# A change to a kernel

A Trainium2 kernel in raw Bass. Each change is traced through the code before it is run; then its result is given, and at the end why.

## The inputs

From the reference program:

~~~python
kernel_name = 'mk_seq_preln_d1_jaxref_r4_f6ece6'
~~~

The reference program's inputs, by name, type and shape:

~~~text
L0_attn_x: float32 [2, 2048, 256]
L0_attn_W1q: float32 [256, 256]
L0_attn_b1q: float32 [256]
L0_attn_W2q: float32 [256, 256]
L0_attn_b2q: float32 [256]
L0_attn_W1k: float32 [256, 256]
L0_attn_b1k: float32 [256]
L0_attn_W2k: float32 [256, 256]
L0_attn_b2k: float32 [256]
L0_attn_W1v: float32 [256, 256]
L0_attn_b1v: float32 [256]
L0_attn_W2v: float32 [256, 256]
L0_attn_b2v: float32 [256]
L0_attn_ln_w: float32 [256]
L0_attn_ln_b: float32 [256]
L0_ffn_tile_sigs: float32 [8, 32]
L0_ffn_W: float32 [8, 256, 256]
L0_ffn_b: float32 [8, 256]
~~~

## The kernel

This version passes the check below. Parts that the changes do not touch are left out, as marked.

~~~python
from contextlib import ExitStack
import concourse.bass as bass
from concourse import mybir
F32 = mybir.dt.float32
F32R = mybir.dt.float32r
I32 = mybir.dt.int32
ALU = mybir.AluOpType
ACT = mybir.ActivationFunctionType
AX_X = mybir.AxisListType.X
P = 128
NB = 2
T = 2048
# ... lines 13 to 15 left out
CH = GT // P
PER = T // GT
STEPS = NB * PER
LAST = STEPS - 1
NT = 8
# ... lines 21 to 43 left out
def mk_seq_kernel(nc, x, w1, w2, bias_cols, rows3, sigs2, ffn_w, ffn_b, pe, out):
# ... lines 45 to 48 left out
    with ExitStack() as ctx:
# ... lines 50 to 106 left out
        ring = [ps(f"ring{i}") for i in range(3)]
        sc_ps = ps("sc_ps")
        o_ps = [ps(f"o_ps{i}") for i in range(2)]
        s_ps = ps("s_ps")
        w_ps = ps("w_ps")
# ... lines 112 to 148 left out
        q_lo = sem("q_lo")
        eye_set = sem("eye_set")
        k_hi = sem("k_hi")
        k_lo = sem("k_lo")
# ... lines 153 to 155 left out
        ktok_hi = sem("ktok_hi")
        ktok_lo = sem("ktok_lo")
        scores = sem("scores")
        sc_mask = sem("sc_mask")
# ... lines 160 to 226 left out
        past = sb("past", [P, CLASSES * NT])
        passed = sb("passed", [P, 1])
        classes = sb("classes", [P, 1])
        column = sb("column", [P, 1], I32)
        tile_i = sb("tile_i", [1, SLOTS], I32)
        slot_i = sb("slot_i", [P, NB, NJ], I32)
        in_h32 = h32[:, :, :].rearrange("p m n -> p (m n)")
        attention = ExitStack()
        hT = attention.enter_context(nc.sbuf_tensor("hT", [P, 6, 2, GT], F32R))
        peT = hT[0:2 * DP, 4:6].rearrange("p m a n -> p (m a n)")
        attention.close()
        H_ROWS = 6 * GT // ROW
        T_ROWS = 12 * GT // ROW
        ALL_ROWS = H_ROWS + T_ROWS
        REUSED = SLOTS - ALL_ROWS
        in_hT = sb("slot_rows", [P, T_ROWS, ROW])
        def row_buf(n):
            i = n % ALL_ROWS
            if i < H_ROWS:
                return in_h32[:, i * ROW:i * ROW + ROW]
            return in_hT[:, i - H_ROWS]
        LOADS = 8
        PAIRS = (SLOTS - AMID) // 2
        assert AMID + 2 * PAIRS == SLOTS
        def t_bank(n):
            return sc_ps if n < AHEAD else ring[1]
        def pair_t(m):
            return [ring[0], sc_ps, ring[1]][m % 3]
        Y_BANKS = 5
        def pair_y(m):
            return [ring[2], w_ps, o_ps[1], s_ps, o_ps[0]][m % Y_BANKS]
        def pair_xb(m, a):
            if m % XB < 2:
                return xnT[:, m % XB].rearrange("p k n -> p (k n)")[:, a * GT:a * GT + GT]
            return xb_all[:, m % XB * 2 - 4:m % XB * 2 - 2].rearrange("p r a n -> p (r a n)")[:, a * GT:a * GT + GT]
        def pair_rows(m):
            i = (AMID + 2 * m) % ALL_ROWS
            if i + 2 <= H_ROWS:
                return in_h32[:, i * ROW:i * ROW + 2 * ROW].rearrange("p (b d) -> p b d", b=2)
# ... lines 266 to 272 stand in the diff
            return [q_eye[:, k, j:CH, 0, :], q_low[:, k, j:CH, :]]
        off_at = [0, 3 * P, 5 * P]
        sc_off = ktok[:, :, :, :].rearrange("p a c d -> p a (c d)")
        sc_bank = [sc_ps[:, 0:4 * P], ring[2][:, 0:3 * P], ring[0][:, 0:2 * P], ring[0][:, 2 * P:3 * P]]
        last_o = [o_ps[0], o_ps[1], s_ps, o_ps[0]]
        def dense_rows(e):
            return xres[LAST % XR][:, CH - DENSE + e, :]
        rconst = sem("rconst")
        tiles_in = sem("tiles_in")
        rv = sem("rv")
        rp = sem("rp")
        tile_less = sem("tile_less")
        tile_set = sem("tile_set")
        ones_set = sem("ones_set")
        wf_t = sem("wf_t")
        wf_hi = sem("wf_hi")
        wf_lo = sem("wf_lo")
        slot_in = [sem(f"slot_in{i}") for i in range(LOADS)]
        xnb_done = sem("xnb_done")
        xb_t = sem("xb_t")
        xb_hi = sem("xb_hi")
        xb_lo = sem("xb_lo")
        y_ps = sem("y_ps")
        y_done = sem("y_done")
        sent = [sem(f"sent{i}") for i in range(2)]
        dense_ps = sem("dense_ps")
        dense_done = sem("dense_done")
        dense_sent = sem("dense_sent")
        gate_dve = sem("gate_dve")
        block = ctx.enter_context(nc.Block())
        def alone(eng, gate):
            eng.sem_inc(gate, 1)
        def cols(c):
            return slice(c * P, (c + 1) * P)
        def splits_before(s, c):
            return SPLITS * (s // PER) + CH * (s % PER) + c
        def has_state(s, c):
            return s % PER > 0 or c > 0
        def tiles_turned(s):
            return min(s, 3) + max(0, min(s - 3, 1)) * 2 + max(0, s - 4)
# ... lines 313 to 381 left out
        def _(te):
# ... lines 383 to 387 left out
                                         stop=stop and k == n - 1 and i == 2, skip_group_check=check)
                return last
            def wpair(m, k, n0, n1):
                return [w_sp[:, m, a, k, n0:n1] for a in range(2)]
            def kept_busy(n):
                for i in range(n):
                    te.matmul(ring[2][:, :], warm_r[:, 0:P], warm_r[:, :], start=True, stop=True)
            def first_transposes():
                te.wait_ge(xn_half, 1)
                for k in range(KC):
                    for c in range(2):
                        te.transpose(ring[k][:, cols(c)], xn[:, c, cols(k)], ident[:, :])
                kept_busy(WARM[1])
                te.wait_ge(xn_done, 1)
                for k in range(KC):
                    for c in range(2, CH):
                        last = te.transpose(ring[k][:, cols(c)], xn[:, c, cols(k)], ident[:, :])
                    last.then_inc(fill, 1)
            def front_transposes(s):
                te.wait_ge(xn_done, s + 1)
                te.wait_ge(v_sum, 2 * s)
                for k in range(KC):
                    for c in range(CH):
                        last = te.transpose(ring[k][:, cols(c)], xn[:, c, cols(k)], ident[:, :])
                    last.then_inc(fill, 1)
            tiles = []
            def tile_number():
                n = len(tiles)
                if n < SLOTS:
                    if n == 0:
                        te.wait_ge(tiles_in, 16)
                    tiles.append(te.value_load(tile_i[0:1, n:n + 1], min_val=0, max_val=(NT - 1) * C))
            def bank_free(s, m):
                te.wait_ge(h_lo_dve, PARTS * s + m + 1)
            def front_h(s, ms, first):
                for m in ms:
                    if 4 <= s < 8:
                        tile_number()
                        tile_number()
# ... lines 427 to 433 stand in the diff
                        te.wait_ge(w_lo, m // 2)
                    for k in range(KC):
                        if m == 0:
                            te.wait_ge(xnT_lo, 2 * s + 1 + k)
                        last = mm3(ring[(2 + m) % 3][:, :], [wpair(m // 2, k, m % 2 * P, m % 2 * P + P)],
                                   [[xnT[:, a, k, :] for a in range(2)]], start=k == 0, stop=k == KC - 1)
                    last.then_inc(fill, 1)
            def rests_made(s, which):
                te.wait_ge(h_lo_dve, PARTS * s + 2 * which + 2)
            def front_qk(s, which, first):
                rests_made(s, which)
                if first:
                    te.wait_ge(w_lo, 3 + which)
                for j in (2 * which, 2 * which + 1):
                    if j < 3:
                        bank_free(s, 3 + j)
                    else:
                        te.wait_ge(q_lo, 2 * s + 1)
                    mm3(ring[(8 + j) % 3][:, :], [wpair(3 + which, k, j % 2 * P, j % 2 * P + P) for k in range(KC)],
                        [[hT[:, 2 * which + k, a, :] for a in range(2)] for k in range(KC)]).then_inc(fill, 1)
            def front_v(s, first):
                rests_made(s, 2)
                if first:
                    te.wait_ge(w_lo, 5)
                for j in range(2):
                    if j == 0:
                        te.wait_ge(q_lo, 2 * s + 2)
                    else:
                        te.wait_ge(k_lo, 2 * s + 1)
                    for c in (2 * j, 2 * j + 1):
                        last = mm3(ring[j][:, c % 2 * C:c % 2 * C + C],
# ... lines 465 to 478 stand in the diff
                    both = kept[c][:, :].rearrange("p (a n) -> p a n", a=2)
                    for k in range(KC):
                        wide = both[:, :, 0:P] if k else kept[c][:, 0:2 * P].rearrange("p (a n) -> p a n", a=2)
                        k_hi_c, k_lo_c = [kT[:, a, k, cols(c)] for a in range(2)]
                        te.matmul(wide, k_hi_c, q_eye[:, k, c], start=k == 0, stop=False, skip_group_check=True)
                        te.matmul(o, k_hi_c, q_low[:, k, c, :], start=False, stop=False, skip_group_check=True)
                        last = te.matmul(wide, k_lo_c, q_eye[:, k, c], start=False, stop=k == KC - 1,
                                         skip_group_check=True)
                    last.then_inc(scores, 1)
            def back_chunk(s, c):
                back_state(s, c)
                back_scores(s, c)
            def back_state(s, c):
                i = CH * s + c
                if i >= 2:
                    te.wait_ge(o_sq, i - 1)
                o = o_ps[c % 2][:, 0:C]
                seen = has_state(s, c)
                if seen:
                    te.wait_ge(s_lo, splits_before(s, c))
                    mm3(o, [q_chunk(k, c) for k in range(KC)],
                        [[state[:, a, k * C:k * C + C] for a in range(2)] for k in range(KC)], stop=False)
                if c == 0:
                    te.wait_ge(v_lo, 2 * s + 2)
                vs = [vtok[:, a, c, :] for a in range(2)]
                if not seen:
                    te.wait_ge(zeroed, s // PER + 1)
                if state_kept(s, c):
                    te.wait_ge(ktok_lo, CH * s + c + 1)
                    for k in range(KC):
                        last = mm3(s_ps[:, k * C:k * C + C], [[ktok[:, a, c, cols(k)] for a in range(2)]], [vs],
                                   start=False, check=True)
                    last.then_inc(s_ready, 1)
            def back_scores(s, c):
                if c == 0:
# ... lines 514 to 520 stand in the diff
                for k in range(KC):
                    for o in range(KC):
                        last = te.transpose(w_ps[:, k * C + o * P:k * C + o * P + P],
                                            tile_stage[t % 2][:, o, cols(k)], ident[:, :])
                last.then_inc(wf_t, 1)
            def route_scores():
                te.wait_ge(rv, SIGNED)
                te.wait_ge(table_in, 16)
                for j in range(NJ):
                    last = te.matmul(sc_ps[:, j * NT:j * NT + NT], peT[:, cols(j)], sgn_r[:, :],
                                     start=True, stop=True)
                last.then_inc(rp, 1)
            def route_counts():
                te.wait_ge(rv, MATCHED)
                te.wait_ge(rconst, 5)
                oh = onehot[:, :, :].rearrange("p t j -> p (t j)")
                te.matmul(sc_ps[:, 128:256], lower[:, :], oh, start=True, stop=True)
                te.matmul(sc_ps[:, 256:384], ones[:, :], oh, start=True, stop=True).then_inc(rp, 1)
            te.wait_ge(warm_set, 1)
            kept_busy(WARM[0])
            te.wait_ge(consts, 2)
            first_transposes()
            kept_busy(WARM[2])
            front_h(0, range(4), True)
            route_scores()
            front_h(0, (4, 5), True)
            front_qk(0, 0, True)
            front_qk(0, 1, True)
# ... lines 549 to 555 stand in the diff
                if i < Y_BANKS:
                    te.wait_ge(y_done, AMID + PAIRS + i - Y_BANKS + 1)
                else:
                    te.wait_ge(dense_done, 2 * (i - Y_BANKS + 1))
                mm3(pair_y(PAIRS + i)[:, :], [[pair_xb(PAIRS, a)[:, cols(2 * e + k)] for a in range(2)] for k in range(KC)],
                    [[wf[:, a, k, 2 * g * C:2 * g * C + 2 * C] for a in range(2)] for k in range(KC)]
                    ).then_inc(dense_ps, 1)
            def last_scores(j):
                if j == 0:
                    te.wait_ge(q_lo, 2 * STEPS)
                    te.wait_ge(k_lo, 2 * STEPS)
                    te.wait_ge(sc_lo, LAST)
                    te.wait_ge(xb_lo, AHEAD)
                elif j == 2:
                    te.wait_ge(v_sum, 2 * STEPS - 1)
                last = mm3(sc_bank[j].rearrange("p (c n) -> p c n", n=P),
                           [[kT[:, a, k, cols(j)] for a in range(2)] for k in range(KC)],
                           [q_from(k, j) for k in range(KC)])
                if j != 2:
                    last.then_inc(scores, 1)
            def last_state(c):
                if c == 0:
                    te.wait_ge(s_lo, splits_before(LAST, 0))
                i = CH * LAST + c
                if c < 2:
                    te.wait_ge(o_sq, i - 1)
                elif c == 3:
                    te.wait_ge(o_cen, i - 2)
                mm3(last_o[c][:, 0:C], [q_chunk(k, c) for k in range(KC)],
                    [[state[:, a, k * C:k * C + C] for a in range(2)] for k in range(KC)], stop=False)
            def last_out(c):
                if c == 0:
                    te.wait_ge(v_lo, 2 * STEPS)
                    te.wait_ge(off_lo, 3)
                    te.wait_ge(sc_lo, STEPS)
                pairs = []
                for j in range(c):
                    at = off_at[j] + (c - j - 1) * P
                    pairs.append([sc_off[:, a, at:at + P] for a in range(2)])
# ... lines 595 to 606 left out
                    te.wait_ge(xb_lo, n)
                for k in range(KC):
                    last = te.transpose(t_bank(n)[:, cols(k)], xn[:, n % CH, cols(k)], ident[:, :])
                last.then_inc(xb_t, 1)
            def slot_products(n):
                te.wait_ge(xb_lo, n + 1)
                if n == 0:
                    te.wait_ge(wf_lo, NT)
                else:
                    te.wait_ge(y_done, n)
                mm3(w_ps[:, 0:C], [[xb_all[:, n % XB, a, cols(k)] for a in range(2)] for k in range(KC)],
                    [[wf[:, a, k, bass.ds(tiles[n], C)] for a in range(2)] for k in range(KC)]).then_inc(y_ps, 1)
            def pair_transposes(m):
                te.wait_ge(xnb_done, AMID + 2 * m + 2)
                if m == 0:
                    te.wait_ge(off_lo, 3)
                    te.wait_ge(diagonal, CH - 1)
                elif m == 2:
                    te.wait_ge(xb_lo, AMID)
                elif m > 2:
                    te.wait_ge(xb_lo, AMID + m - 2)
                for i in range(4):
                    last = te.transpose(pair_t(m)[:, cols(i)], xn[:, (AMID + 2 * m + i // 2) % CH, cols(i % 2)], ident[:, :])
                last.then_inc(xb_t, 1)
            def pair_products(m):
                te.wait_ge(xb_lo, AMID + m + 1)
                if m == 0:
                    te.wait_ge(off_lo, 3)
                    te.wait_ge(diagonal, CH - 1)
                elif m == 1:
                    te.wait_ge(y_done, AMID)
                elif m < Y_BANKS:
                    te.wait_ge(o_cen, CH * STEPS)
                else:
                    te.wait_ge(y_done, AMID + m - Y_BANKS + 1)
                for h in range(2):
                    t = tiles[AMID + 2 * m + h]
                    last = mm3(pair_y(m)[:, h * C:h * C + C],
                               [[pair_xb(m, a)[:, cols(2 * h + k)] for a in range(2)] for k in range(KC)],
# ... lines 646 to 652 stand in the diff
                front_h(s + 1, (1,), False)
# ... lines 654 to 678 stand in the diff
            back_chunk(s, 1)
            front_h(LAST, (2, 3), False)
            slot_products(0)
            slot_transposes(1)
            back_chunk(s, 2)
            front_h(LAST, (4,), False)
            slot_products(1)
            slot_transposes(2)
            front_h(LAST, (5,), False)
            back_chunk(s, 3)
            slot_products(2)
            slot_transposes(3)
            front_qk(LAST, 0, False)
            slot_products(3)
            slot_transposes(4)
            front_qk(LAST, 1, False)
            slot_products(4)
            slot_transposes(5)
            front_v(LAST, False)
            slot_products(5)
            last_scores(0)
            slot_transposes(6)
            last_scores(1)
            last_scores(2)
            last_scores(3)
            last_state(0)
            last_state(1)
            slot_products(6)
            slot_transposes(7)
            last_out(0)
            last_out(1)
            last_state(2)
            slot_products(7)
            slot_transposes(8)
            last_out(2)
            last_state(3)
            slot_products(8)
            last_out(3)
            pair_transposes(0)
# ... lines 718 to 726 left out
        def _(act):
# ... lines 728 to 731 left out
            def xnT_rounded(s):
                for k in range(KC):
                    act.wait_ge(fill, FILLS * s + 1 + k)
                    nc.scalar.copy(xnT[:, 0, k, :], ring[k][:, :]).then_inc(xnT_hi, 1)
            def hidden(s, m):
                act.wait_ge(fill, FILLS * s + 3 + m)
                full = ring[(2 + m) % 3][:, :]
                nc.scalar.activation(full, ring[(2 + m) % 3][:, :], ACT.Gelu,
# ... lines 740 to 742 left out
            def q_rounded(s, j):
# ... lines 744 to 746 left out
                nc.scalar.activation(q_eye[:, j, :, 0, :], ring[(8 + j) % 3][:, :].rearrange("p (c n) -> p c n", c=CH),
                                     ACT.Identity,
                                     bias=b2c[:, Q, j:j + 1]).then_inc(q_hi, 1)
            def k_rounded(s, j):
                act.wait_ge(fill, FILLS * s + 11 + j)
                nc.scalar.activation(kT[:, 0, j, :], ring[(10 + j) % 3][:, :], ACT.Identity,
# ... lines 753 to 756 left out
            def scores_rounded(s):
                if s < LAST:
                    act.wait_ge(sc_mask, CH * s + CH)
# ... lines 760 to 762 left out
            def ktok_rounded(s, c):
                act.wait_ge(scores, CH * s + c + 1)
                nc.scalar.copy(ktok[:, 0, c, :], kept[c][:, P:P + C]).then_inc(ktok_hi, 1)
# ... lines 766 to 770 left out
                i = CH * s + c
                act.wait_ge(o_cen, i + 1)
                if s:
                    act.wait_ge(o_sq, i + 1 - CH)
                    act.wait_ge(var2, s)
                nc.scalar.activation(o_junk[:, c, :], o_ps[c % 2][:, 0:C], ACT.Square, accum_out=sq2[:, c:c + 1]
                                     ).then_inc(o_sq, 1)
            def lead_norm(s, cs):
                if cs[0] == 0:
                    act.wait_ge(shift1, s)
                    act.wait_ge(fill, FILLS * (s - 1) + 2)
                for c in cs:
                    last = nc.scalar.activation(xn[:, c, :], xt[s % 2][:, c, :], ACT.Identity, bias=sh1[:, c:c + 1],
                                                scale=rs1[:, c:c + 1])
                if cs[-1] == CH - 1:
                    last.then_inc(xn_done, 1)
            def tile_rounded(t):
                act.wait_ge(wf_t, t + 1)
                nc.scalar.copy(wf[:, 0, :, t * C:t * C + C], w_ps[:, :].rearrange("p (k n) -> p k n", k=KC)
                               ).then_inc(wf_hi, 1)
            act.wait_ge(w_in[0], 16)
            nc.scalar.copy(w_sp[:, 0, 0, :, :], w_stage[:, 0, :, :]).then_inc(w1q_hi, 1)
            xnT_rounded(0)
            act.wait_ge(cols_in, 16)
            for m in range(6):
                if m == 4:
                    act.wait_ge(rp, 1)
                hidden(0, m)
            act.wait_ge(blank_set, 2)
            act.dma_start(sorted_rows.rearrange("(n p) d -> p n d", p=P),
                          blank[:, :].unsqueeze(1).broadcast_to([P, SLOTS, ROW])).then_inc(blank_in, 16)
            q_rounded(0, 0)
            lead_norm(1, (0,))
            q_rounded(0, 1)
            lead_norm(1, (1,))
            k_rounded(0, 0)
            lead_norm(1, (2,))
            k_rounded(0, 1)
            lead_norm(1, (3,))
# ... lines 810 to 816 stand in the diff
                    act.wait_ge(slot_in[n % LOADS], 16 * (n // LOADS) + 16)
                else:
                    act.wait_ge(shift3, STEPS + 1)
                if n >= AMID + CH:
                    act.wait_ge(xb_t, AMID + (n - CH - AMID) // 2 + 1)
                elif n >= CH:
                    act.wait_ge(xb_t, n - CH + 1)
                else:
                    act.wait_ge(fill, FILLS * LAST + 2)
                r = row_buf(n) if n < SLOTS else dense_rows(n - SLOTS)
                nc.scalar.activation(xn[:, n % CH, 0:C - 1], r[:, 0:C - 1], ACT.Identity, bias=r[:, SHIFT:SHIFT + 1],
                                     scale=r[:, RSTD:RSTD + 1]).then_inc(xnb_done, 1)
            def pair_norm(m):
                slot_norm(AMID + 2 * m)
                slot_norm(AMID + 2 * m + 1)
            def pair_rounded(m):
                act.wait_ge(xb_t, AMID + m + 1)
                if m < 2:
                    act.wait_ge(fill, FILLS * LAST + 8)
                elif m < XB:
                    act.wait_ge(y_ps, AMID)
                else:
                    act.wait_ge(y_ps, AMID + m - XB + 1)
                nc.scalar.copy(pair_xb(m, 0), pair_t(m)[:, :]).then_inc(xb_hi, 1)
            def slot_rounded(n):
                act.wait_ge(xb_t, n + 1)
                if n == 0:
                    act.wait_ge(res_done, STEPS)
                if n >= XB:
                    act.wait_ge(y_ps, n - XB + 1)
                nc.scalar.copy(xb_all[:, n % XB, 0, :], t_bank(n)[:, 0:C]).then_inc(xb_hi, 1)
            def last_rounded(j):
                act.wait_ge(diagonal, j + 1)
# ... lines 850 to 856 stand in the diff
                hidden(s + 1, 1)
                out_squared(s, 0)
                state_rounded(s, 1)
                hidden(s + 1, 2)
                hidden(s + 1, 3)
                out_squared(s, 1)
                state_rounded(s, 2)
                if s == 3:
                    tile_rounded(3)
                elif s > 3:
                    tile_rounded(s + 1)
                else:
                    tile_rounded(s)
                hidden(s + 1, 4)
                lead_norm(s + 2, (0,))
                hidden(s + 1, 5)
                if s == 3:
                    tile_rounded(4)
                out_squared(s, 2)
                out_squared(s, 3)
                q_rounded(s + 1, 0)
                state_rounded(s, 3)
                q_rounded(s + 1, 1)
                lead_norm(s + 2, (1,))
                k_rounded(s + 1, 0)
                lead_norm(s + 2, (2,))
                k_rounded(s + 1, 1)
                lead_norm(s + 2, (3,))
# ... lines 885 to 894 stand in the diff
            slot_norm(0)
            tile_rounded(NT - 1)
            hidden(LAST, 1)
            out_squared(s, 0)
            slot_rounded(0)
            state_rounded(s, 1)
            slot_norm(1)
            hidden(LAST, 2)
            hidden(LAST, 3)
            out_squared(s, 1)
            slot_rounded(1)
            state_rounded(s, 2)
            slot_norm(2)
            hidden(LAST, 4)
            slot_rounded(2)
            slot_norm(3)
            hidden(LAST, 5)
            out_squared(s, 2)
            out_squared(s, 3)
            slot_rounded(3)
            slot_norm(4)
            q_rounded(LAST, 0)
            state_rounded(s, 3)
            slot_norm(5)
            q_rounded(LAST, 1)
            slot_rounded(4)
            slot_norm(6)
            k_rounded(LAST, 0)
            k_rounded(LAST, 1)
            slot_rounded(5)
            slot_norm(7)
            v_rounded(LAST, 0)
            v_rounded(LAST, 1)
            last_rounded(0)
            slot_rounded(6)
            last_rounded(1)
            slot_norm(8)
            last_rounded(2)
            slot_norm(9)
# ... lines 934 to 944 left out
        def _(dve):
# ... lines 946 to 975 left out
            def xnT_rest(s):
                for k in range(KC):
                    dve.wait_ge(xnT_hi, 2 * s + 1 + k)
                    nc.vector.tensor_tensor(xnT[:, 1, k, :], ring[k][:, :], xnT[:, 0, k, :].bitcast(F32),
                                            ALU.subtract).then_inc(xnT_lo, 1)
            def h_rest(s, m):
                dve.wait_ge(h_hi, 6 * s + m + 1)
                nc.vector.tensor_tensor(hT[:, m, 1, :], ring[(2 + m) % 3][:, :], hT[:, m, 0, :].bitcast(F32),
                                        ALU.subtract).then_inc(h_lo_dve, 1)
            def q_rest(s, js=(0, 1)):
                for j in js:
                    dve.wait_ge(q_hi, 2 * s + 1 + j)
                    nc.vector.scalar_tensor_tensor(out=q_low[:, j], in0=ring[(8 + j) % 3][:, :].rearrange("p (c n) -> p c n", c=CH),
                                                   scalar=b2c[:, Q, j:j + 1], in1=q_eye[:, j, :, 0, :].bitcast(F32),
                                                   op0=ALU.add, op1=ALU.subtract).then_inc(q_lo, 1)
            def k_rest(s, j):
                dve.wait_ge(k_hi, 2 * s + 1 + j)
                nc.vector.scalar_tensor_tensor(out=kT[:, 1, j, :], in0=ring[(10 + j) % 3][:, :],
                                               scalar=b2c[:, K, j:j + 1], in1=kT[:, 0, j, :].bitcast(F32),
                                               op0=ALU.add, op1=ALU.subtract).then_inc(k_lo, 1)
            def chunk_rest(s, c):
                dve.wait_ge(ktok_hi, CH * s + c + 1)
                nc.vector.tensor_tensor(ktok[:, 1, c, :], kept[c][:, P:P + C], ktok[:, 0, c, :].bitcast(F32),
                                        ALU.subtract).then_inc(ktok_lo, 1)
                nc.vector.tensor_tensor(sc32[:, cols(c)], kept[c][:, 0:P], tril[:, :], ALU.mult).then_inc(sc_mask, 1)
            def v_biased(s, j):
                dve.wait_ge(fill, FILLS * s + 13 + j)
                nc.vector.tensor_tensor(v32[:, 2 * j:2 * j + 2, :], ring[j][:, :].rearrange("p (c d) -> p c d", c=2),
# ... lines 1004 to 1033 left out
            def x1_final(s, cs):
                if cs[0] == 0 or s == LAST:
                    dve.wait_ge(o_cen, CH * s + (CH if s < LAST else cs[-1] + 1))
                    dve.wait_ge(rstd2, s + 1 + (s == LAST) * (cs[0] // 2))
                    dve.wait_ge(res_done, s + 1)
                for c in cs:
# ... lines 1040 to 1042 left out
            def x1_stats(s, cs):
                dve.wait_ge(x1_made, CH * s + cs[-1] + 1)
                for c in cs:
                    last = nc.vector.bn_stats(st3[:, c, :], xres[s % XR][:, c, 0:C])
                last.then_inc(stat3, 1)
            def x1_var(s, cs):
                part = s + 1 + (s == LAST) * (cs[0] // 2)
                these = slice(cs[0], cs[-1] + 1)
# ... lines 1051 to 1054 left out
                for c in cs:
# ... lines 1056 to 1061 left out
            def tile_rest(t):
                dve.wait_ge(wf_hi, t + 1)
                nc.vector.tensor_tensor(wf[:, 1, :, t * C:t * C + C], w_ps[:, :].rearrange("p (k n) -> p k n", k=KC),
                                        wf[:, 0, :, t * C:t * C + C].bitcast(F32), ALU.subtract).then_inc(wf_lo, 1)
# ... lines 1066 to 1081 left out
            def route_argmax():
                dve.wait_ge(rp, 1)
                dve.wait_ge(rconst, 6)
                link(nc.vector.tensor_copy(rsc[:, :, :], sc_ps[:, 0:NJ * NT].rearrange("p (j t) -> p t j", t=NT)))
# ... lines 1086 to 1090 left out
            def route_ranks():
                dve.wait_ge(rp, 2)
                link(nc.vector.tensor_copy(ranks[:, :, :, :].rearrange("p a t j -> p (a t j)"), sc_ps[:, 128:384]))
# ... lines 1094 to 1160 left out
            dve.wait_ge(w1q_hi, 1)
            nc.vector.tensor_tensor(w_sp[:, 0, 1, :, :], w_stage[:, 0, :, :], w_sp[:, 0, 0, :, :].bitcast(F32),
                                    ALU.subtract).then_inc(w1q_lo, 1)
            xnT_rest(0)
            route_signs()
            dve.wait_ge(w_in[3], 16)
            nc.vector.tensor_scalar(w_stage[:, 3, :, :], w_stage[:, 3, :, :], INV_SCALE, None,
                                    ALU.mult).then_inc(w_scaled, 1)
            dve.wait_ge(w_in[5], 16)
            nc.vector.tensor_reduce(w_mean[:, :], w_stage[:, 5, :, :], AX_X, ALU.add).then_inc(w_even, 1)
            dve.wait_ge(w_even, 1)
            nc.vector.tensor_scalar(w_mean[:, :], w_mean[:, :], -1.0 / C, None, ALU.mult).then_inc(w_even, 1)
            dve.wait_ge(w_even, 2)
            nc.vector.tensor_tensor(w_stage[:, 5, :, :], w_stage[:, 5, :, :],
                                    w_mean[:, :].unsqueeze(2).broadcast_to([P, KC, C]), ALU.add).then_inc(w_even, 1)
            for m in range(3):
                h_rest(0, m)
            dve.wait_ge(cols_in, 16)
            nc.vector.tensor_scalar(b2c[:, Q, :], b2c[:, Q, :], INV_SCALE, None, ALU.mult).then_inc(w_scaled, 1)
            h_rest(0, 3)
            lead_stat(1)
            h_rest(0, 4)
            lead_var(1)
            h_rest(0, 5)
            dve.wait_ge(w_scaled, 2)
            q_rest(0, (0,))
            dve.wait_ge(w_lo, 3)
            dve.wait_ge(rows_in_place, 16)
            route_argmax()
            q_rest(0, (1,))
            k_rest(0, 0)
            nc.vector.tensor_reduce(b_mean[:, :], b2v_row[:, :], AX_X, ALU.add).then_inc(b_even, 1)
            dve.wait_ge(b_even, 1)
            nc.vector.tensor_scalar(b_mean[:, :], b_mean[:, :], -1.0 / C, None, ALU.mult).then_inc(b_even, 1)
            dve.wait_ge(b_even, 2)
            nc.vector.tensor_scalar(b2v_row[:, :], b2v_row[:, :], b_mean[:, 0:1], None, ALU.add).then_inc(b_even, 1)
            k_rest(0, 1)
            dve.wait_ge(b_even, 3)
            route_ranks()
# ... lines 1200 to 1208 stand in the diff
            def slot_rest(n):
                dve.wait_ge(xb_hi, n + 1)
                nc.vector.tensor_tensor(xb_all[:, n % XB, 1, :], t_bank(n)[:, 0:C],
                                        xb_all[:, n % XB, 0, :].bitcast(F32), ALU.subtract).then_inc(xb_lo, 1)
            def slot_out(n):
                dve.wait_ge(y_ps, n + 1)
                r = row_buf(n)[:, 0:C]
                nc.vector.tensor_tensor(r, w_ps[:, 0:C], r, ALU.add).then_inc(y_done, 1)
            def pair_rest(m):
                dve.wait_ge(xb_hi, AMID + m + 1)
                nc.vector.tensor_tensor(pair_xb(m, 1), pair_t(m)[:, :], pair_xb(m, 0).bitcast(F32),
                                        ALU.subtract).then_inc(xb_lo, 1)
            def pair_out(m):
                dve.wait_ge(y_ps, AMID + m + 1)
                y = pair_y(m)[:, :].rearrange("p (b c) -> p b c", b=2)
                r = pair_rows(m)
                if r is not None:
                    last = nc.vector.tensor_tensor(r[:, :, 0:C], y, r[:, :, 0:C], ALU.add)
                else:
                    for h in range(2):
                        r = row_buf(AMID + 2 * m + h)[:, 0:C]
                        last = nc.vector.tensor_tensor(r, y[:, h, :], r, ALU.add)
                last.then_inc(y_done, 1)
            def dense_out(e, t):
                i = NT // 2 * e + t // 2
                dve.wait_ge(dense_ps, i + 1)
                if t:
                    dve.wait_ge(dense_done, NT * e + t)
                j = NJ - DENSE + e
                nc.vector.scalar_tensor_tensor(out=dense_rows(e)[:, 0:C], in0=pair_y(PAIRS + i)[:, t % 2 * C:t % 2 * C + C],
                                               scalar=onehot[:, t, j:j + 1], in1=dense_rows(e)[:, 0:C],
                                               op0=ALU.mult, op1=ALU.add).then_inc(dense_done, 1)
            def last_masked(j):
                dve.wait_ge(scores, CH * LAST + min(j, 2) + 1)
                made = nc.vector.tensor_tensor(sc32[:, cols(j)], sc_bank[j][:, 0:P], tril[:, :], ALU.mult)
                if j != 2:
                    made.then_inc(diagonal, 1)
            def last_v_rest(j):
                dve.wait_ge(v_hi, 2 * LAST + 1 + j)
# ... lines 1248 to 1254 left out
            for s in range(LAST - 1):
# ... lines 1256 to 1258 left out
                h_rest(s + 1, 1)
                if s:
                    x1_var(s - 1, range(CH))
                state_rest(s, 1)
                out_centred(s, 1)
                if s == 0:
                    route_blocks()
                elif s == 1:
                    route_chosen()
                lead_stat(s + 2)
                h_rest(s + 1, 2)
                lead_var(s + 2)
                h_rest(s + 1, 3)
                state_rest(s, 2)
                out_centred(s, 2)
                if s == 3:
                    tile_rest(3)
                elif s > 3:
                    tile_rest(s + 1)
                else:
                    tile_rest(s)
                if s == 0:
                    route_order()
                elif s == 1:
                    route_slots()
                elif s == 2:
                    route_tables()
                h_rest(s + 1, 4)
                h_rest(s + 1, 5)
                out_centred(s, 3)
                if s == 3:
                    tile_rest(4)
                q_rest(s + 1, (0,))
                state_rest(s, 3)
                q_rest(s + 1, (1,))
                x1_final(s, (0,))
                k_rest(s + 1, 0)
                x1_final(s, (1,))
                k_rest(s + 1, 1)
# ... lines 1298 to 1306 stand in the diff
                out_centred(s + 1, 0)
            s = LAST - 1
            dve.wait_ge(fill, FILLS * LAST + 2)
            nc.vector.memset(xn[:, :, C - 1:C], 1.0).then_inc(ones_set, 1)
            h_rest(LAST, 0)
            x1_stats(s - 1, range(CH))
            tile_rest(NT - 1)
            h_rest(LAST, 1)
            x1_var(s - 1, range(CH))
            slot_rest(0)
            state_rest(s, 1)
            out_centred(s, 1)
            h_rest(LAST, 2)
            h_rest(LAST, 3)
            slot_out(0)
            slot_rest(1)
            state_rest(s, 2)
            out_centred(s, 2)
            h_rest(LAST, 4)
            slot_out(1)
            slot_rest(2)
            h_rest(LAST, 5)
            out_centred(s, 3)
            slot_out(2)
            slot_rest(3)
            q_rest(LAST)
            slot_out(3)
            slot_rest(4)
            x1_final(s, range(CH))
            k_rest(LAST, 0)
            x1_stats(s, range(CH))
            k_rest(LAST, 1)
            x1_var(s, range(CH))
            state_rest(s, 3)
            slot_out(4)
            slot_rest(5)
            v_biased(LAST, 0)
            v_biased(LAST, 1)
            slot_out(5)
# ... lines 1346 to 1385 left out
        def _(pool):
# ... lines 1387 to 1421 left out
            def rstd_out(s, cs=range(CH)):
                part, these = s + 1, slice(cs[0], cs[-1] + 1)
# ... lines 1424 to 1426 left out
                else:
                    part = s + 1 + cs[0] // 2
                    pool.wait_ge(o_aggr, cs[-1] + 1)
# ... lines 1430 to 1432 left out
            def rstd_x1(s, cs=range(CH)):
                part, these = s + 1 + (s == LAST) * (cs[0] // 2), slice(cs[0], cs[-1] + 1)
# ... lines 1435 to 1444 left out
            def rows_sorted(s, cs):
                pool.wait_ge(shift3, s + 1 + (s == LAST) * (cs[0] // 2))
                for c in cs:
# ... lines 1448 to 1484 left out
            nc.gpsimd.tensor_copy(q_eye[:, :, :, 1, :].rearrange("p k c n -> p (k c) n"),
                                  ident[:, :].unsqueeze(1).broadcast_to([P, KC * CH, P])).then_inc(eye_set, 1)
# ... lines 1487 to 1586 left out
~~~

## The check

Each version is built for the chip and then run in the instruction-level simulator with its race detector on. The run must end, and the outputs must be finite and agree with the reference within bounds. A version can fail by a data race, a semaphore race, a deadlock, NaN or inf, wrong values, a read of memory that it has not written, or a refusal by the build. The simulator fills memory that was never written with NaN and refuses most reads of bytes that still belong to an earlier tile. The race detector takes semaphore waits and drains, with what follows from them, as order. Queue order serves between TensorE's matmuls and transposes, except in the row-tile case below; on another engine it does not order a compute instruction's write after an earlier compute instruction's read, whatever the distance. It also counts as data races, when nothing orders them, two engines on one PSUM bank and 32-partition quadrant, reads included; two matmuls from different row tiles of one tiling mode into one bank and quadrant; and two Pool instructions in which different Q7 cores both read or both write the same 16 partitions, the cores being counted from each operand's start partition. A wait on an engine's compute instruction covers its earlier compute instructions. Most reads of SBUF or PSUM bytes last written under another tensor's name are refused, padding included.

## Change 1, to the kernel above

~~~diff
--- before.py
+++ after.py
@@ -266,7 +266,7 @@
             if i >= H_ROWS and i + 2 <= ALL_ROWS:
                 return in_hT[:, i - H_ROWS:i - H_ROWS + 2, :]
             return None
-        kept = [sc_ps, w_ps, ring[2], sc_ps]
+        kept = [sc_ps, ring[2], w_ps, sc_ps]
         def q_chunk(k, c):
             return [q_eye[:, k, c, 0, :], q_low[:, k, c, :]]
         def q_from(k, j):
@@ -427,7 +427,7 @@
                     if m >= 3:
                         bank_free(s, m - 3)
                     elif m == 0 and s:
-                        te.wait_ge(sc_mask, CH * s - 1)
+                        te.wait_ge(sc_mask, CH * s - 2)
                     if first and m == 0:
                         te.wait_ge(w1q_lo, 1)
                     elif first and m % 2 == 0:
@@ -465,14 +465,15 @@
                                    [[hT[:, 4 + k, a, cols(c)] for a in range(2)] for k in range(KC)],
                                    [wpair(5, k, 0, C) for k in range(KC)])
                     last.then_inc(fill, 1)
-            def front_scores(s):
-                te.wait_ge(q_lo, 2 * s + 2)
-                te.wait_ge(k_lo, 2 * s + 2)
-                if s == 0:
-                    te.wait_ge(eye_set, 1)
-                else:
-                    te.wait_ge(wf_lo, tiles_turned(s))
-                for c in range(CH):
+            def front_scores(s, cs):
+                if cs[0] == 0:
+                    te.wait_ge(q_lo, 2 * s + 2)
+                    te.wait_ge(k_lo, 2 * s + 2)
+                    if s == 0:
+                        te.wait_ge(eye_set, 1)
+                for c in cs:
+                    if c == 2 and s:
+                        te.wait_ge(wf_lo, tiles_turned(s))
                     if c == CH - 1:
                         te.wait_ge(sc_mask, CH * s + 1)
                     o = kept[c][:, 0:P]
@@ -514,7 +515,8 @@
                     te.wait_ge(sc_lo, s + 1)
                 mm3(o_ps[c % 2][:, 0:C], [[scT[:, a, cols(c)] for a in range(2)]],
                     [[vtok[:, a, c, :] for a in range(2)]], start=not has_state(s, c)).then_inc(o_ready, 1)
-            def tile_weights(t):
+            def tile_weights(t, s):
+                te.wait_ge(sc_mask, CH * s + CH - 1)
                 te.wait_ge(tile_set, t + 1)
                 if t:
                     te.wait_ge(wf_lo, t)
@@ -549,7 +551,9 @@
             route_counts()
             front_v(0, True)
             te.wait_ge(rv, MATCHED + 1)
-            front_scores(0)
+            front_scores(0, (0, 1))
+            front_transposes(1)
+            front_scores(0, (2, 3))
             def dense_products(e, g):
                 i = NT // 2 * e + g
                 te.wait_ge(xb_lo, AMID + PAIRS + 1)
@@ -646,7 +650,6 @@
                                [[wf[:, a, k, bass.ds(t, C)] for a in range(2)] for k in range(KC)])
                 last.then_inc(y_ps, 1)
             for s in range(LAST - 1):
-                front_transposes(s + 1)
                 back_state(s, 0)
                 front_h(s + 1, (0,), False)
                 back_scores(s, 0)
@@ -654,25 +657,26 @@
                 back_chunk(s, 1)
                 front_h(s + 1, (2, 3), False)
                 if s == 3:
-                    tile_weights(3)
+                    tile_weights(3, s)
                 elif s > 3:
-                    tile_weights(s + 1)
+                    tile_weights(s + 1, s)
                 else:
-                    tile_weights(s)
+                    tile_weights(s, s)
                 back_chunk(s, 2)
                 front_h(s + 1, (4, 5), False)
                 if s == 3:
-                    tile_weights(4)
+                    tile_weights(4, s)
                 back_chunk(s, 3)
                 front_qk(s + 1, 0, False)
                 front_qk(s + 1, 1, False)
                 front_v(s + 1, False)
-                front_scores(s + 1)
+                front_scores(s + 1, (0, 1))
+                front_transposes(s + 2)
+                front_scores(s + 1, (2, 3))
             s = LAST - 1
-            front_transposes(LAST)
             back_state(s, 0)
             front_h(LAST, (0,), False)
-            tile_weights(NT - 1)
+            tile_weights(NT - 1, s)
             back_scores(s, 0)
             front_h(LAST, (1,), False)
             slot_transposes(0)
@@ -810,7 +814,9 @@
             v_rounded(0, 0)
             ktok_rounded(0, 0)
             v_rounded(0, 1)
-            for c in range(1, CH):
+            ktok_rounded(0, 1)
+            xnT_rounded(1)
+            for c in (2, 3):
                 ktok_rounded(0, c)
             def slot_norm(n):
                 if n < SLOTS:
@@ -850,7 +856,6 @@
                 w = (CH - 1 - j) * P
                 nc.scalar.copy(sc_off[:, 0, off_at[j]:off_at[j] + w], sc_bank[j][:, P:P + w]).then_inc(off_hi, 1)
             for s in range(LAST - 1):
-                xnT_rounded(s + 1)
                 scores_rounded(s)
                 state_rounded(s, 0)
                 hidden(s + 1, 0)
@@ -885,10 +890,11 @@
                 v_rounded(s + 1, 0)
                 ktok_rounded(s + 1, 0)
                 v_rounded(s + 1, 1)
-                for c in range(1, CH):
+                ktok_rounded(s + 1, 1)
+                xnT_rounded(s + 2)
+                for c in (2, 3):
                     ktok_rounded(s + 1, c)
             s = LAST - 1
-            xnT_rounded(LAST)
             scores_rounded(s)
             state_rounded(s, 0)
             hidden(LAST, 0)
@@ -1200,9 +1206,11 @@
             v_biased(0, 0)
             v_biased(0, 1)
             dve.wait_ge(consts, 4)
-            for c in range(CH):
+            for c in (0, 1):
                 chunk_rest(0, c)
             xnT_rest(1)
+            for c in (2, 3):
+                chunk_rest(0, c)
             scores_rest(0)
             state_rest(0, 0)
             out_centred(0, 0)
@@ -1298,9 +1306,11 @@
                 v_biased(s + 1, 0)
                 x1_final(s, (2,))
                 v_biased(s + 1, 1)
-                for c in range(CH):
+                for c in (0, 1):
                     chunk_rest(s + 1, c)
                 xnT_rest(s + 2)
+                for c in (2, 3):
+                    chunk_rest(s + 1, c)
                 scores_rest(s + 1)
                 state_rest(s + 1, 0)
                 x1_final(s, (3,))
~~~

### Trace

1. The diff, hunk by hunk.
- `kept`: chunk 1 moves from `w_ps` to `ring[2]`, chunk 2 from `ring[2]` to `w_ps`.
- `front_h`, m == 0: the `sc_mask` wait drops from `CH * s - 1` to `CH * s - 2`.
- `front_scores(s, cs)`: the `q_lo`/`k_lo`/`eye_set` waits run only when `cs[0] == 0`; the `wf_lo` wait moves to c == 2.
- `tile_weights(t, s)`: new wait `sc_mask >= CH * s + CH - 1`.
- PE prologue: scores 0,1; `front_transposes(1)`; scores 2,3.
- PE loop and tail: the leading transposes are removed, and `front_transposes(s + 2)` goes inside the scores. `tile_weights` calls pass `s`.
- ACT prologue, loop and tail: `xnT_rounded` moves between ktok 1 and ktok 2.
- DVE prologue and loop: `xnT_rest` moves between chunks 1 and 2.

2. Is each transpose set made exactly once? `CH` must be 4, since `kept` has four entries, so GT = 512, PER = 4, STEPS = 8 and LAST = 7. PE: `first_transposes` gives 0, the prologue gives 1, and loop s = 0..5 gives 2..7. ACT `xnT_rounded`: 0, 1, then 2..7. DVE `xnT_rest`: 0, 1, then 2..7. The three agree.

3. Does the `fill` numbering survive? Per step the PE increments are transposes 1,2, hidden 3..8, q 9,10, k 11,12 and v 13,14. Score matmuls increment `scores`, not `fill`. The transposes of s+2 still follow v of s+1 and precede hidden of s+2, so `FILLS * s + n` keeps its meaning in `hidden`, `lead_norm` and `slot_norm`.

4. Bank `ring[2]` under chunk 1: who used it last? In `front_qk`, `ring[(8 + j) % 3]` gives j=0 → 2, j=1 → 0, j=2 → 1, j=3 → 2. The last use is K half 1, read by `k_rounded` and then `k_rest`, which increments `k_lo`. `front_scores` with cs (0,1) waits `k_lo >= 2*s + 2` before c = 0, which covers `ring[2]` at c = 1.

5. Who overwrites `ring[2]` next? `front_transposes` writes `ring[0]` and `ring[1]` only. Score chunks 2 and 3 use `w_ps` and `sc_ps`. Next is `front_h(s+1, (0,))`, into `ring[(2 + 0) % 3]`, with `sc_mask >= CH*(s+1) - 2`. For step 1 that is 2, meaning chunks 0 and 1 of step 0 are masked. For step 4 it is 14, chunk 1 of step 3. For LAST it is 26, chunk 1 of step 6. The mask instruction follows the ktok subtraction on DVE, which waited on ACT's `ktok_hi`, so both engines' reads are covered. The lowered number matches the new table exactly.

6. Bank `w_ps` under chunk 2, the write side. Before c = 2, `wf_lo >= tiles_turned(s)`. s=1: 1, tile 0 turned in iteration 0. s=3: 3. s=4: 3+2 = 5, tiles 3 and 4 in iteration 3. s=5: 6, tile 5. s=6: 7, tile 6. Each equals all tiles turned so far, and `tile_rest` is the last reader. At s = 0 no tile has been turned.

7. Bank `w_ps`, the next overwrite. The old `front_h` wait used to cover it (chunk 1). Now `tile_weights(t, s)` waits `CH*s + 3`: 3 at s = 0, 15 at s = 3 (both tile calls), 27 at s = 6. That is chunk 2 of the same step, masked. In the tail `tile_weights(NT - 1, s)` runs before `back_scores(s, 0)`, and its own wait at 27 holds it. `slot_products(0)` then waits `wf_lo >= NT`.

8. Can the new wait hang? `chunk_rest(s, 2)` sits on DVE before iteration s begins. It needs `ktok_hi` for chunk 2, hence PE scores chunk 2 of step s, issued before iteration s on PE. No cycle.

9. Bank `sc_ps`: chunk 0 of step s+1 follows chunk 3 of step s. `back_scores(s, 0)` waits `sc_lo >= s + 1`, and DVE issues `scores_rest(s)` after chunk 3's mask, so it is covered. Within a step, c = 3 waits `sc_mask >= CH*s + 1`. The prologue keeps `te.wait_ge(rv, MATCHED + 1)` ahead of the first scores. In the tail `slot_transposes(0)` comes after `back_scores(6, 0)`.

10. Banks `ring[0]` and `ring[1]`, now filled earlier. Their last writer is `front_v(s+1)`. The transposes of s+2 wait `v_sum >= 2*(s+2)`, i.e. both `v_biased` of s+1. The body of `v_rounded` is left out; whether ACT reads the ring there cannot be seen. The bias is a row, and `v32` is made by the DVE sum, which points to ACT reading `v32`. After the transposes, `front_h` m=0 waits `xnT_lo` for both k before m=1 takes `ring[0]` and m=2 takes `ring[1]`.

11. Is `xn` ready and safe? The transposes of s+2 wait `xn_done >= s + 3`, from `lead_norm(s + 2, (3,))`, which ACT issues after `k_rounded(s+1, 1)` and before `v_rounded(s+1, 0)`. In the prologue `lead_norm(1, (3,))` likewise comes earlier. The next writer of `xn`, `lead_norm(s+3, (0,))`, waits the `fill` of those transposes. The DVE memset of the ones column waits `FILLS * LAST + 2`.

12. `xnT` is a single buffer, now rewritten earlier. `xnT_rounded(s+2)` waits on fills of transposes issued after all `front_h(s+1)` matmuls, and the Trainium skill's TensorE page states that matmuls complete in program order. PE had already waited on `xnT_lo` of s+1, so DVE's earlier reads are ordered too. DVE's write of half 1 waits `xnT_hi`, which carries the same chain.

13. Could the interleave deadlock? PE: scores 0,1; T; scores 2,3. ACT: v0 and v1 around ktok 0, then ktok 1, xnT, ktok 2,3. DVE: v_biased 0,1, chunks 0,1, xnT rest, chunks 2,3. T needs `v_sum`, earlier on DVE than any chunk, and `xn_done`, earlier on ACT. ktok 1 needs scores 1, before T. Scores 3 needs the mask of chunk 0, before xnT rest. All point backwards. DVE's `x1_final(s, (2,))` precedes `v_biased(s+1, 1)` and needs Pool's `rstd2` and `res_done` of step s. Pool's lines are left out; those values belong to step s, and nothing printed ties them to scores 2,3 of s+1.

14. Accumulation bits: each chunk's first wide matmul has `start=k == 0`, and k = 1 writes columns 256:384 of the same bank, whose bits were cleared. The transposes between chunks touch other banks, so no open group is disturbed. Shapes are unchanged, since `w_ps` and `ring[2]` already served these views.

15. Other buffers: `kT`, `q_eye` and `q_low` of step s+1 are rewritten only after fills of the next step, behind scores 2,3 on PE. `sc32` for s+1 is written after `ktok_hi`, which ACT raises after `scores_rounded(s)`. `ktok` chunk c of s+1 is written after `scores` of s+1, behind `back_state(s, c)`.

16. Forecast: no fault follows from the printed lines. The riskiest new access is tile transposes into `w_ps` after chunk 2, closed by `te.wait_ge(sc_mask, CH * s + CH - 1)`; next is `front_h` into `ring[2]`, closed by `CH * s - 2`. What remains is the unseen Pool and `v_rounded` code. The version should pass.

Verdict before the run: it passes the check (chance of passing: 91 in 100).

### Result

The version passed the check. It also gave the right result on a Trainium2 chip.

## Why change 1 passed

A near version failed with a data race:

~~~text
PsumBankConflict: PSUM bank conflict (core 0): PE WRITE(w_ps) and the earlier Activation READ(w_ps) both use PSUM bank 7, partitions 0-31, and nothing orders them: the earlier instruction is Activation instruction #262 and engine PE is only synchronized with Activation instructions through #261.
Prior Instruction I-4109 : ACT TensorCopy wait:S[scores]>=27 out=[dt.float32r@ktok_set+512:[[2048, 128], [1, 256]]] in=[dt.float32@w_ps_set+128:[[512, 128], [1, 256]]]  update:S[ktok_hi]++1
[cut]
~~~

From that version to this one:

~~~diff
--- before.py
+++ after.py
@@ -516,5 +516,6 @@
                 mm3(o_ps[c % 2][:, 0:C], [[scT[:, a, cols(c)] for a in range(2)]],
                     [[vtok[:, a, c, :] for a in range(2)]], start=not has_state(s, c)).then_inc(o_ready, 1)
-            def tile_weights(t):
+            def tile_weights(t, s):
+                te.wait_ge(sc_mask, CH * s + CH - 1)
                 te.wait_ge(tile_set, t + 1)
                 if t:
@@ -657,13 +658,13 @@
                 front_h(s + 1, (2, 3), False)
                 if s == 3:
-                    tile_weights(3)
+                    tile_weights(3, s)
                 elif s > 3:
-                    tile_weights(s + 1)
+                    tile_weights(s + 1, s)
                 else:
-                    tile_weights(s)
+                    tile_weights(s, s)
                 back_chunk(s, 2)
                 front_h(s + 1, (4, 5), False)
                 if s == 3:
-                    tile_weights(4)
+                    tile_weights(4, s)
                 back_chunk(s, 3)
                 front_qk(s + 1, 0, False)
@@ -676,5 +677,5 @@
             back_state(s, 0)
             front_h(LAST, (0,), False)
-            tile_weights(NT - 1)
+            tile_weights(NT - 1, s)
             back_scores(s, 0)
             front_h(LAST, (1,), False)
~~~

The easiest place to break is `w_ps`, which now holds score chunk 2. In the loop, every `tile_weights` call follows `back_scores(s, 0)`, whose `sc_lo >= s + 1` wait already lies behind the chunk masks. In the tail, `tile_weights(NT - 1, s)` comes before `back_scores(s, 0)`. By then the furthest `sc_mask` wait that PE has passed is the lowered one in `front_h(LAST, (0,))`, `CH * 7 - 2` = 26: chunk 1 of step 6. The old value, 27, reached chunk 2.

The new `te.wait_ge(sc_mask, CH * s + CH - 1)` gives 24 + 3 = 27. DVE's mask of chunk 2 follows `ktok_hi` 27, so that one wait covers both the ACT and the DVE read of `w_ps`.

The near version lacked it. Its message names ACT reading `w_ps` with `wait:S[scores]>=27`, which is `ktok_rounded(6, 2)`, against a PE write of `w_ps`, likely the tile transposes of `tile_weights(NT - 1)`. PE was synchronized only through Activation #261, likely the second `xnT_rounded(7)` copy, reached through the `xnT_lo` waits in `front_h`.

The rule that two engines need order on one bank and quadrant, reads included, comes from the message and from the PSUM page. The near version was not run on a chip.

The trace in hindsight. Step 7 decided it: it gave 27 at s = 6 and saw that in the tail the tile transposes run before `back_scores(s, 0)`, held by their own wait. Recounts agree: `front_h` waits 2, 14 and 26; `tiles_turned` gives 1, 3, 5, 6, 7; transposes cover steps 0 to 7 once each. Step 10 inferred from the `v32` sum what the left-out `v_rounded` reads, and step 13 left Pool's lines open. The pass shows that neither makes a race or a deadlock under the checker, without showing what those lines say. The chip gave the right result as well.

To carry over. When score chunks swap PSUM banks and a shared wait is lowered to match, recount for each bank its next writer, above all in the tail, where a call may stand before the wait that covers it in the loop.
